# A change to a kernel

A Trainium2 kernel in Tile for eight cores. Each change is traced through the code before it is run; then its result is given, and at the end why.

## The inputs

From the reference program:

~~~python
kernel_name = 'mk_adj_resnorm_d4_adj_512_45ee3c'
~~~

The reference program's inputs, by name, type and shape, before any split over the cores:

~~~text
x: bfloat16 [2708, 512]
adj: bfloat16 [2708, 2708]
L0_gnn_W: bfloat16 [512, 512]
L0_gnn_b: bfloat16 [512]
L1_gnn_W: bfloat16 [512, 512]
L1_gnn_b: bfloat16 [512]
L2_gnn_W_stack: bfloat16 [2, 512, 1024]
L3_gnn_W: bfloat16 [8, 512, 64]
L3_gnn_b: bfloat16 [8, 64]
~~~

## The kernel

This version passes the check below.

~~~python
from concourse import bass, mybir
from concourse.replica_groups import get_cc_xor_peer_info
BF = mybir.dt.bfloat16
F32 = mybir.dt.float32
OP = mybir.AluOpType
ACT = mybir.ActivationFunctionType
AX = mybir.AxisListType
ET = mybir.EngineType
NN = 2708
D = 512
R8 = 8
Q = 113
QP = 114
QM = 112
NS = 7
NT = 3
NO = Q * NT
NP = NO * R8
GROUPS = [list(range(8))]
NK = NS * NT
NM = QM * NT * R8
NL = NN - NM
ROWS = "R p f -> S p R f"
def input_shard_spec():
    return {}
def kernel(tc, ins, outs):
    nc = tc.nc
    x_d, a_d = ins["x"], ins["adj"]
    out = outs[0]
    pid = nc.sync.partition_id()
    start = nc.s_assert_within(pid * 336, 0, 2352, skip_runtime_bounds_check_because="a core index is at most 7")
    last2 = nc.s_assert_within(
        (pid & 3) + NM + 16, 0, NN - 1, skip_runtime_bounds_check_because="a core index is at most 7")
    with (
        tc.sbuf_pool(name="sb", bufs=1) as sb,
        tc.psum_pool(name="ps", bufs=8) as ps,
        tc.manual_schedule(engines={ET.PE, ET.Pool, ET.DVE, ET.Activation, ET.SP}),
    ):
        uid = [0]
        def nm_(p):
            uid[0] += 1
            return "%s_%d" % (p, uid[0])
        def bank(shape, dt=F32):
            return ps.tile(shape, dt, tag="b", name=nm_("bk"))
        def S(shape, dt=BF, tag=None, name="t"):
            n = nm_(name)
            return sb.tile(shape, dt, tag=tag or n, name=n)
        def blk(b, n):
            return b[:, 0:n * QP].rearrange("p (a b) -> p a b", a=n)[:, :, 0:Q]
        tails = [S([128, D]) for _ in range(4)]
        nc.vector.memset(tails[0][:], 0.0)
        anat = [S([Q, NN], tag=tg) for tg in ("p0", "p1", "bigC0")]
        xtail = S([128, D])
        nc.gpsimd.memset(xtail[:], 0.0)
        xs = [S([128, NS, D], tag="bigA%d" % t) for t in range(NT)]
        xp = x_d[0:NM, :].rearrange("(p s) f -> p (s f)", s=NK)
        def tail_row(m, t):
            return m[bass.ds(last2, 1), :] if t == 2 else m[bass.ds(pid + (NM + 8 * t), 1), :]
        def load_a(rt):
            nc.sync.dma_start(
                out=anat[rt][0:QM, :],
                in_=a_d[bass.ds(start, 336), :].rearrange("(q t) c -> t q c", t=NT)[rt])
            nc.sync.dma_start(out=anat[rt][QM:Q, :], in_=tail_row(a_d, rt))
        def load_x(eng, j, s0=0, s1=NS):
            eng.dma_start(
                out=xs[j][:, s0:s1, :].rearrange("p s f -> p (s f)"),
                in_=xp[:, (NS * j + s0) * D:(NS * j + s1) * D])
        load_x(nc.scalar, 0, 0, 2)
        load_a(0)
        load_a(1)
        load_x(nc.sync, 0, 2, NS)
        load_a(2)
        load_x(nc.sync, 1, 0, 4)
        load_x(nc.sync, 1, 4, NS)
        wsl = S([64, 2, D])
        whsl, w1sl = S([128, D]), S([64, D])
        wst = ins["L2_gnn_W_stack"][:, :, :]
        nc.sync.dma_start(out=whsl[:], in_=wst.rearrange("l f e -> (l f) e")[bass.ds(pid * 128, 128), 0:D])
        nc.sync.dma_start(out=w1sl[:], in_=ins["L1_gnn_W"][bass.ds(pid * 64, 64), :])
        nc.sync.dma_start(
            out=wsl[:], in_=wst[:, bass.ds(pid * 64, 64), D:2 * D].rearrange("l f e -> f l e"))
        load_x(nc.sync, 2)
        nc.sync.dma_start(out=xtail[:NL, :], in_=x_d[NM:NN, :])
        xown = S([Q, NT, D])
        nc.sync.dma_start(
            out=xown[0:QM, :, :], in_=x_d[bass.ds(start, 336), :].rearrange("(q t) f -> q t f", t=NT))
        for t in range(NT):
            nc.sync.dma_start(out=xown[QM:Q, t, :], in_=tail_row(x_d, t))
        w0 = S([128, 4, D])
        nc.sync.dma_start(out=w0[:], in_=ins["L0_gnn_W"][:, :].rearrange("(c p) o -> p c o", p=128))
        b0, b1, b3 = S([Q, D]), S([Q, D]), S([Q, D])
        nc.sync.dma_start(out=b0[:], in_=ins["L0_gnn_b"][:].partition_broadcast(Q))
        nc.sync.dma_start(out=b1[:], in_=ins["L1_gnn_b"][:].partition_broadcast(Q))
        wh = [S([128, 4, D]) for l in range(2)]
        w3 = S([128, 4, 8, 64])
        def late_loads():
            nc.gpsimd.memset(b3[0:1, 0:1], 0.0)
            nc.sync.dma_start(
                out=b3[:], in_=ins["L3_gnn_b"][:, :].rearrange("h e -> (h e)").partition_broadcast(Q))
            for l in range(2):
                nc.sync.dma_start(out=wh[l][:], in_=wst[l, :, 0:D].rearrange("(c p) o -> p c o", p=128))
            for h in range(8):
                nc.sync.dma_start(
                    out=w3[:, :, h, :], in_=ins["L3_gnn_W"][h, :, :].rearrange("(c p) e -> p c e", p=128))
        nc.scalar.preload_act_table_set("natural_log_exp_and_others")
        ident = S([128, 128])
        nc.gpsimd.memset(ident[:], 1.0)
        nc.gpsimd.affine_select(
            out=ident[:], in_=ident[:], compare_op=OP.is_equal, fill=0.0, base=0,
            pattern=[[-1, 128]], channel_multiplier=1,
        )
        eps = S([128, 2], F32)
        nc.gpsimd.memset(eps[:, 0:1], 1e-5)
        nc.gpsimd.memset(eps[:, 1:2], 1e-8)
        atail = S([128, NT, Q])
        nc.gpsimd.memset(atail[:], 0.0)
        ptl = S([128, NT, Q])
        nc.gpsimd.memset(ptl[:], 0.0)
        for tl in tails[1:]:
            nc.gpsimd.memset(tl[:], 0.0)
        def warm(n):
            b = bank([128, 512])
            for i in range(n):
                nc.tensor.matmul(
                    b[:], lhsT=tails[0][:, 0:128], rhs=tails[0][:], start=(i == 0), stop=(i == n - 1),
                    skip_group_check=True)
        warm(10)
        at = [S([128, NS, NT, Q]) for t in range(NT)]
        deg, degm, dinv, rsum, dis, dg = (S([Q, NT], F32) for _ in range(6))
        diag = S([Q, NT, Q])
        junks = S([Q, 4, NP], tag="gt")
        def transpose_a(rt):
            av = anat[rt][:, 0:NM].rearrange("q (p s) -> q s p", s=NK)
            for t in range(NT):
                b = bank([128, 1024], BF)
                for s in range(NS):
                    nc.tensor.transpose(
                        b[:, s * QP:s * QP + Q], av[:, NT * s + t, :], ident[:Q, :Q])
                if t == 2:
                    nc.tensor.transpose(
                        b[:NL, NS * QP:NS * QP + Q], anat[rt][:, NM:NN], ident[:Q, :Q])
                    nc.vector.tensor_copy(atail[:NL, rt, :], b[:NL, NS * QP:NS * QP + Q])
                if t == 1:
                    nc.scalar.copy(at[t][:, :, rt, :], blk(b, NS))
                else:
                    nc.vector.tensor_copy(at[t][:, :, rt, :], blk(b, NS))
        def degrees(rt):
            c = slice(rt, rt + 1)
            nc.vector.tensor_scalar(
                out=junks[:, rt, 0:NN], in0=anat[rt][:], scalar1=0.0, scalar2=None,
                op0=OP.not_equal, op1=OP.add, accum_out=deg[:, c])
            nc.vector.tensor_scalar(out=degm[:, c], in0=deg[:, c], scalar1=1.0, scalar2=None, op0=OP.max)
            nc.vector.tensor_scalar(out=dg[:, c], in0=degm[:, c], scalar1=1.0, scalar2=None, op0=OP.add)
            nc.vector.tensor_scalar(
                out=diag[:, rt, :], in0=ident[:Q, :Q], scalar1=dg[:, c], scalar2=None, op0=OP.mult)
            nc.vector.reciprocal(dinv[:, c], degm[:, c])
            nc.scalar.activation(
                out=junks[:, 3, 0:NN], in_=anat[rt][:], func=ACT.Copy, accum_out=rsum[:, c])
        def agg(acc, rt, xk, xtl, ak, atl, ts, s0=0, s1=NS, first=False, last=False, fs=range(4)):
            for t in (ts if isinstance(ts, tuple) else (ts,)):
                for s in range(s0, s1) if t < NT else (0,):
                    for f in fs:
                        fsl = slice(f * 128, (f + 1) * 128)
                        lhsT = xk[t][:, s, fsl] if t < NT else xtl[:, fsl]
                        rhs = ak[t][:, s, rt, :] if t < NT else atl[:, rt, :]
                        two = isinstance(acc, list)
                        o = acc[f // 2][:, (f % 2) * Q:(f % 2) * Q + Q] if two else acc[:, f * Q:(f + 1) * Q]
                        nc.tensor.matmul(
                            o, lhsT=lhsT, rhs=rhs,
                            start=(first and s == 0 and (f % 2 == 0 if two else f == 0)),
                            stop=(last and (f % 2 == 1 if two else f == 3)), skip_group_check=True)
        def evac(acc, rt):
            g = S([128, 4, Q], tag="aggT%d" % rt)
            nc.scalar.copy(g[:].rearrange("p a b -> p (a b)"), acc[:, 0:4 * Q])
            return g
        def agg_end(acc, rt, between, *args, dve=False):
            g = S([128, 4, Q], tag="aggT%d" % rt)
            for h in range(2):
                agg(acc[h:h + 1] * 2, rt, *args, (NT - 1, NT), last=True, fs=(2 * h, 2 * h + 1))
                (nc.vector.tensor_copy if dve and h else nc.scalar.copy)(
                    g[:, 2 * h:2 * h + 2, :].rearrange("p a b -> p (a b)"), acc[h][:, 0:2 * Q])
                if h == dve:
                    between()
            return g
        def proj(g, w, p=None):
            fresh = p is None
            p = bank([Q, 512]) if fresh else p
            for f in range(4):
                rhs = w[:, f]
                o = p[:] if len(rhs.shape) == 2 else p[:].rearrange("q (r o) -> q r o", r=R8)
                nc.tensor.matmul(
                    o, lhsT=g[:, f, :], rhs=rhs, start=(fresh and f == 0), stop=(f == 3), skip_group_check=True)
            return p
        st = S([Q, NT, 6], F32)
        mv = S([Q, NT, 2], F32)
        rs = S([Q, NT], F32)
        def ln_stats(y, rt):
            nc.vector.bn_stats(out=st[:, rt, :], in_=y)
            nc.vector.bn_aggr(out=mv[:, rt, :], in_=st[:, rt, :])
        def rstd(rt):
            nc.scalar.activation(out=rs[:, rt:rt + 1], in_=mv[:, rt, 1:2], func=ACT.Ln, bias=eps[:Q, 0:1])
            nc.scalar.activation(out=rs[:, rt:rt + 1], in_=rs[:, rt:rt + 1], func=ACT.Exp, scale=-0.5)
        def norm(o, y, rt, sc=None, eng=None):
            (eng or nc.vector).tensor_scalar(
                out=o, in0=y, scalar1=mv[:, rt, 0:1],
                scalar2=(rs[:, rt:rt + 1] if sc is None else sc),
                op0=OP.subtract, op1=OP.mult)
        def ytile(rt):
            return S([Q, D], F32, tag="y%d" % rt)
        def res(which):
            return [S([Q, D], F32, tag="%s%d" % (which, rt)) for rt in range(NT)]
        def big(which):
            return [S([128, NS, D], tag="big%s%d" % (which, t)) for t in range(NT)]
        def bigT():
            return S([128, NT, R8, 4, Q], tag="gt")
        def xrow(rt):
            return S([Q, D], tag="xr%d" % rt)
        def make_xT(xr, rt):
            b = bank([128, 1024], BF)
            for f in range(4):
                nc.tensor.transpose(b[:, f * QP:f * QP + Q], xr[:, f * 128:(f + 1) * 128], ident[:Q, :Q])
            o = S([128, 4, Q], tag="xTo%d" % rt)
            nc.scalar.copy(o[:], blk(b, 4))
            return o
        def send_rows(cc, g, tl, xr, rt, sem):
            n = cc.remote_dma_broadcast_einops(
                g[rt][:], xr[0:QM, :], remote_sem=sem, repeat="R (a s) f -> S (R a) s f", sizes=dict(a=16))
            n += cc.remote_dma_broadcast_einops(
                tl[rt * 8:(rt + 1) * 8, :], xr[QM:Q, :], remote_sem=sem, repeat="R p f -> S (R p) f")
            return n
        def share_row(cc, g, tl, xr, rt, sem):
            n = send_rows(cc, g, tl, xr, rt, sem)
            cc.wait_inc(sem, n, acquire=[g[rt][:], tl[rt * 8:(rt + 1) * 8, :]])
        def send_T(cc, gT, xT, rt, sem):
            return cc.remote_dma_broadcast_einops(
                gT[:, rt, :, :, :].rearrange("p r f q -> p r (f q)"), xT[:].rearrange("p f q -> p (f q)"),
                remote_sem=sem, repeat=ROWS)
        a0 = (xs, xtail, at, atail)
        accs = {}
        def agg0(rt, j, s0=0, s1=NS, first=False):
            for s in range(s0, s1):
                k = NS * j + s
                for f in range(4):
                    nc.tensor.matmul(
                        accs[rt][:, f * Q:(f + 1) * Q], lhsT=xs[j][:, s, f * 128:(f + 1) * 128],
                        rhs=at[k % NT][:, k // NT, rt, :], start=(first and s == 0 and f == 0), stop=False,
                        skip_group_check=True)
        def fin0(rt):
            agg(accs[rt], rt, *a0, NT)
            for f in range(4):
                nc.tensor.matmul(
                    accs[rt][:, f * Q:(f + 1) * Q], lhsT=xown[:, rt, f * 128:(f + 1) * 128],
                    rhs=diag[:, rt, :], start=False, stop=(f == 3), skip_group_check=True)
            return evac(accs[rt], rt)
        g1 = big("B")
        x1 = res("ra")
        sc1 = S([Q, NT], F32)
        mfull = S([128, 2, 4, R8, 64])
        whT = S([128, R8, D], tag="bigC1")
        w1g = S([128, R8, 256], tag="pT0")
        w1T = w1g[:].rearrange("p r (c o) -> p c r o", c=4)
        cm = tc.collective(replica_groups=GROUPS, shared_outs=[g[:] for g in g1] + [tails[0][:], mfull[:], whT[:], w1g[:]], sems=5)
        cc = cm.__enter__()
        inc = []
        ys = []
        ys = {}
        def post0(rt, p):
            y = ys[rt] = ytile(rt)
            nc.vector.scalar_tensor_tensor(
                out=y[:], in0=p[:], scalar=dinv[:, rt:rt + 1], in1=b0[:], op0=OP.mult, op1=OP.add)
            nc.vector.scalar_tensor_tensor(
                out=y[:], in0=y[:], scalar=0.0, in1=xown[:, rt, :], op0=OP.max, op1=OP.add)
            ln_stats(y[:], rt)
        def post0b(rt):
            rstd(rt)
            nc.vector.tensor_tensor(out=sc1[:, rt:rt + 1], in0=rs[:, rt:rt + 1], in1=dis[:, rt:rt + 1], op=OP.mult)
            xr = xrow(rt)
            norm(xr[:], ys[rt][:], rt, sc1[:, rt:rt + 1])
            share_row(cc, g1, tails[0], xr, rt, cc.sems[rt])
        transpose_a(0)
        accs[0] = bank([128, 512])
        agg0(0, 0, 0, 1, first=True)
        transpose_a(1)
        agg0(0, 0, 1, NS)
        degrees(0)
        accs[1] = bank([128, 512])
        agg0(1, 0, 0, 4, first=True)
        transpose_a(2)
        degrees(1)
        degrees(2)
        nc.scalar.activation(out=dis[:], in_=rsum[:], func=ACT.Ln, bias=eps[:Q, 1:2])
        nc.scalar.activation(out=dis[:], in_=dis[:], func=ACT.Exp, scale=-0.5)
        agg0(1, 0, 4, NS)
        accs[2] = bank([128, 512])
        agg0(2, 0, first=True)
        pay, wsT = S([128, 768]), S([128, 2, 4, 64])
        b = bank([128, 1024], BF)
        for c in range(4):
            nc.tensor.transpose(b[:, 128 * c:128 * c + 128], whsl[:, 128 * c:128 * c + 128], ident[:])
        for c in range(4):
            nc.tensor.transpose(
                b[:, 512 + 64 * c:576 + 64 * c], w1sl[:, 128 * c:128 * c + 128], ident[:64, :64])
        nc.scalar.copy(pay[:], b[:, 0:768])
        b = bank([128, 1024], BF)
        for l in range(2):
            for e in range(4):
                nc.tensor.transpose(
                    b[:, (4 * l + e) * 64:(4 * l + e) * 64 + 64], wsl[:, l, e * 128:(e + 1) * 128], ident[:64, :64])
        nc.scalar.copy(wsT[:].rearrange("p l e o -> p (l e o)"), b[:, 0:512])
        incw = cc.remote_dma_broadcast_einops(whT[:], pay[:, 0:512], remote_sem=cc.sems[4], repeat=ROWS)
        incw += cc.remote_dma_broadcast_einops(w1g[:], pay[:, 512:768], remote_sem=cc.sems[4], repeat=ROWS)
        cc.wait_inc(cc.sems[4], incw, acquire=[whT[:], w1g[:]])
        agg0(0, 1)
        agg0(1, 1)
        agg0(0, 2)
        e0 = fin0(0)
        agg0(1, 2)
        post0(0, proj(e0, w0))
        e1 = fin0(1)
        post0b(0)
        agg0(2, 1, 0, 4)
        post0(1, proj(e1, w0))
        agg0(2, 1, 4, NS)
        msl = S([128, 2, 4, 64])
        agg0(2, 2)
        e2 = fin0(2)
        post0b(1)
        for l in range(2):
            b = bank([128, 512])
            for f in range(4):
                for e in range(4):
                    nc.tensor.matmul(
                        b[:, f * 64:(f + 1) * 64], lhsT=whT[:, 4 * l + f, e * 128:(e + 1) * 128], rhs=wsT[:, l, e, :],
                        start=(f == 0 and e == 0), stop=(f == 3 and e == 3), skip_group_check=True)
            nc.scalar.copy(msl[:, l, :, :].rearrange("p a b -> p (a b)"), b[:, 0:256])
        post0(2, proj(e2, w0))
        post0b(2)
        incm = cc.remote_dma_broadcast_einops(
            mfull[:].rearrange("p l f r o -> p (l f) r o"), msl[:].rearrange("p l f o -> p (l f) o"),
            remote_sem=cc.sems[3], repeat="R p b o -> S p b R o")
        cc.wait_inc(cc.sems[3], incm, acquire=[mfull[:]])
        late_loads()
        cm.__exit__(None, None, None)
        for rt in range(NT):
            norm(x1[rt][:], ys[rt][:], rt, eng=nc.gpsimd)
            nc.gpsimd.tensor_tensor(out=x1[rt][:], in0=x1[rt][:], in1=b1[:], op=OP.add)
        def conv(args, w, post, postb, mid=lambda i: None, end=None):
            acc = [bank([128, 512]) for _ in range(2)]
            acc.append([bank([128, 512]) for _ in range(2)])
            for rt in range(NT):
                agg(acc[rt], rt, *args, 0, first=True)
            agg(acc[0], 0, *args, 1)
            agg(acc[1], 1, *args, 1)
            agg(acc[0], 0, *args, 2)
            agg(acc[0], 0, *args, NT, last=True)
            e = evac(acc[0], 0)
            agg(acc[1], 1, *args, 2, 0, 4)
            post(0, proj(e, w))
            agg(acc[1], 1, *args, 2, 4, NS)
            agg(acc[1], 1, *args, NT, last=True)
            e = evac(acc[1], 1)
            postb(0)
            agg(acc[2], 2, *args, 1, 0, 4)
            post(1, proj(e, w))
            agg(acc[2], 2, *args, 1, 4, NS)
            mid(0)
            e = agg_end(acc[2], 2, lambda: postb(1), *args)
            if end is not None:
                end(e)
                return
            mid(1)
            post(2, proj(e, w))
            mid(2)
            postb(2)
        def qproj(l, xT, rt):
            q = S([128, 4, Q], tag="qT%d" % rt)
            b = bank([128, 512])
            for o in range(4):
                for f in range(4):
                    nc.tensor.matmul(
                        b[:, o * Q:(o + 1) * Q],
                        lhsT=mfull[:, l, f, 2 * o:2 * o + 2, :].rearrange("p r o -> p (r o)"), rhs=xT[:, f, :],
                        start=(f == 0 and o == 0), stop=(f == 3 and o == 3), skip_group_check=True)
            nc.scalar.copy(q[:].rearrange("p a b -> p (a b)"), b[:, 0:4 * Q])
            return q
        g2, g2T = big("C"), bigT()
        x2 = res("rb")
        xTo, qT, xrs, ys, inc, incT = {}, {}, {}, {}, [], []
        cm = tc.collective(
            replica_groups=GROUPS, shared_outs=[g[:] for g in g2] + [g2T[:]] + [tails[1][:]], sems=2 * NT)
        cc = cm.__enter__()
        def post1(rt, p):
            y = ys[rt] = ytile(rt)
            nc.vector.scalar_tensor_tensor(
                out=y[:], in0=p[:], scalar=dis[:, rt:rt + 1], in1=x1[rt][:], op0=OP.mult, op1=OP.add)
            ln_stats(y[:], rt)
        def post1b(rt):
            rstd(rt)
            xrs[rt] = xrow(rt)
            norm(xrs[rt][:], ys[rt][:], rt)
        def share_T(rt):
            xTo[rt] = make_xT(xrs[rt], rt)
            n = send_T(cc, gT_next, xTo[rt], rt, cc.sems[rt])
            cc.wait_inc(cc.sems[rt], n, acquire=[gT_next[:, rt, :, :, :]])
        gT_next = g2T
        def mid1(i):
            if i > 0:
                qT[i - 1] = qproj(0, xTo[i - 1], i - 1)
            if i < 2:
                share_T(i)
            if i == 1:
                share_row(cc, g2, tails[1], xrs[0], 0, cc.sems[NT])
        conv((g1, tails[0], at, atail), w1T, post1, post1b, mid1)
        def late1(k):
            if k == 1:
                share_T(2)
                return
            qT[2] = qproj(0, xTo[2], 2)
            for rt in range(1, NT):
                share_row(cc, g2, tails[1], xrs[rt], rt, cc.sems[NT + rt])
            cm.__exit__(None, None, None)
            for rt in range(NT):
                norm(x2[rt][:], ys[rt][:], rt, eng=nc.gpsimd)
        def gat(g, tl, gT, qT, w, p2tag, post, postb, late, mid=lambda i: None):
            pT = [S([128, NS, NT, Q], tag="pT%d" % t) for t in range(NT)]
            rinv = S([Q, NT], F32)
            nb = [S([Q, 10], F32, tag="nb%d" % rt) for rt in range(NT)]
            s6 = [S([Q, NT, 2], F32, tag="s6_%d" % rt) for rt in range(NT)]
            sw = [S([Q, NT, 2], F32, tag="sw_%d" % rt) for rt in range(NT)]
            cf = [S([Q, NT], F32, tag="cf%d" % rt) for rt in range(NT)]
            ps_ = [S([Q, NP], tag=tg) for tg in ("p0", "p1", p2tag)]
            parts = {}
            def scores(rt, t):
                bs = parts[rt, t] = []
                for h in range(2):
                    b = bank([Q, 512])
                    n = 4 - h
                    last = t == NT - 1 and h == 1
                    for f in range(4):
                        rhs = gT[:, t, :, f, 0:QM].rearrange("p r (a s) -> p s r a", a=16)[:, 4 * h:4 * h + n]
                        nc.tensor.matmul(
                            b[:, 0:128 * n].rearrange("p (s r a) -> p s r a", s=n, a=16), lhsT=qT[rt][:, f, :],
                            rhs=rhs, start=(f == 0), stop=(f == 3 and not last), skip_group_check=True)
                    if last:
                        for f in range(4):
                            nc.tensor.matmul(
                                b[:, 384:408].rearrange("p (t r) -> p t r", t=NT), lhsT=qT[rt][:, f, :],
                                rhs=gT[:, :, :, f, QM], start=False, stop=(f == 3), skip_group_check=True)
                        nc.vector.memset(b[:, 404:408], -1e30)
                    w_ = (408 if last else 384) if h else 512
                    k = 3 * t + 1 + h
                    nc.vector.tensor_reduce(
                        out=nb[rt][:, k:k + 1], in_=b[:, 0:w_], axis=AX.X, op=OP.max, negate=True)
                    bs.append((b, w_))
                lo = 3 * t if t else 1
                nm = nb[rt][:, 3 * t + 3:3 * t + 4]
                nc.vector.tensor_reduce(out=nm, in_=nb[rt][:, lo:3 * t + 3], axis=AX.X, op=OP.min)
            def exps(rt, t):
                bs = parts.pop((rt, t))
                nm = nb[rt][:, 3 * t + 3:3 * t + 4]
                if t == NT - 1:
                    nc.scalar.activation(
                        out=cf[rt][:], in_=nb[rt][:, 3:10:3], func=ACT.Exp, scale=-1.0, bias=nm)
                    for u in range(NT - 1):
                        pv = ps_[rt][:, 896 * u:896 * u + 896]
                        nc.vector.tensor_scalar(
                            out=pv, in0=pv, scalar1=cf[rt][:, u:u + 1], scalar2=None, op0=OP.mult)
                for h in range(2):
                    b, w_ = bs[h]
                    c0 = 896 * t + 512 * h
                    nc.scalar.activation(
                        out=ps_[rt][:, c0:c0 + w_], in_=b[:, 0:w_], func=ACT.Exp,
                        bias=nm, accum_out=s6[rt][:, t, h:h + 1])
            def sums(rt):
                nc.vector.tensor_tensor(
                    out=sw[rt][:], in0=s6[rt][:], in1=cf[rt][:].unsqueeze(2).to_broadcast([Q, NT, 2]), op=OP.mult)
                nc.vector.tensor_reduce(out=rinv[:, rt:rt + 1], in_=sw[rt][:], axis=AX.XY, op=OP.add)
                nc.vector.reciprocal(rinv[:, rt:rt + 1], rinv[:, rt:rt + 1])
            def ptrans(rt):
                p = ps_[rt]
                for t in range(NT):
                    b = bank([128, 1024], BF)
                    for s in range(NS):
                        nc.tensor.transpose(
                            b[:, s * QP:s * QP + Q], p[:, 896 * t + 128 * s:896 * t + 128 * s + 128], ident[:Q, :Q])
                    if t == NT - 1:
                        nc.tensor.transpose(b[:24, NS * QP:NS * QP + Q], p[:, 2688:2712], ident[:Q, :Q])
                    nc.vector.tensor_tensor(
                        out=pT[t][:, :, rt, :], in0=blk(b, NS), in1=at[t][:, :, rt, :], op=OP.mult)
                    if t == NT - 1:
                        nc.vector.tensor_tensor(
                            out=ptl[:24, rt, :], in0=b[:24, NS * QP:NS * QP + Q], in1=atail[:24, rt, :], op=OP.mult)
            args = (g, tl, pT, ptl)
            for k, (rt, t) in enumerate(((0, 0), (1, 0), (0, 1), (1, 1), (2, 0), (0, 2), (1, 2), (2, 1))):
                scores(rt, t)
                if k == 1 or k == 2:
                    late(k)
                exps(rt, t)
            ptrans(0)
            scores(2, 2)
            exps(2, 2)
            ptrans(1)
            acc = bank([128, 512])
            for t in range(NT):
                agg(acc, 0, *args, t, first=(t == 0))
            agg(acc, 0, *args, NT, last=True)
            e = evac(acc, 0)
            ptrans(2)
            for rt in range(NT):
                sums(rt)
            post(0, proj(e, w), rinv)
            acc = bank([128, 512])
            agg(acc, 1, *args, 0, first=True)
            postb(0)
            agg(acc, 1, *args, 1)
            mid(0)
            agg(acc, 1, *args, 2)
            agg(acc, 1, *args, NT, last=True)
            e = evac(acc, 1)
            acc = [bank([128, 512]) for _ in range(2)]
            agg(acc, 2, *args, 0, first=True)
            post(1, proj(e, w), rinv)
            agg(acc, 2, *args, 1)
            mid(1)
            e = agg_end(acc, 2, lambda: postb(1), *args, dve=True)
            mid(2)
            post(2, proj(e, w), rinv)
            postb(2)
        g3 = big("A")
        qT2 = {}
        cm2 = [None]
        def post2(rt, p, rinv):
            y = ytile(rt)
            nc.vector.scalar_tensor_tensor(
                out=y[:], in0=p[:], scalar=rinv[:, rt:rt + 1], in1=x2[rt][:], op0=OP.mult, op1=OP.add)
            xrs[rt] = S([Q, D], tag="xz%d" % rt)
            nc.vector.scalar_tensor_tensor(
                out=xrs[rt][:], in0=y[:], scalar=0.01, in1=y[:], op0=OP.mult, op1=OP.max)
        def mid2(i):
            nonlocal cc, gT_next
            if i == 0:
                gT_next = bigT()
                cm2[0] = tc.collective(
                    replica_groups=GROUPS, shared_outs=[g[:] for g in g3] + [gT_next[:]] + [tails[2][:]], sems=2 * NT)
                cc = cm2[0].__enter__()
            if i > 0:
                qT2[i - 1] = qproj(1, xTo[i - 1], i - 1)
            if i < 2:
                share_T(i)
                share_row(cc, g3, tails[2], xrs[i], i, cc.sems[NT + i])
        gat(g2, tails[1], g2T, qT, wh[0], "bigB0", post2, lambda rt: None, late1, mid2)
        qT2[1] = qproj(1, xTo[1], 1)
        def late2(k):
            if k == 1:
                share_T(2)
                return
            share_row(cc, g3, tails[2], xrs[2], 2, cc.sems[NT + 2])
            qT2[2] = qproj(1, xTo[2], 2)
            cm2[0].__exit__(None, None, None)
        x3 = [S([Q, D], tag="ra%d" % rt) for rt in range(NT)]
        ys3 = {}
        state = {}
        z1 = dict(xrs)
        def post3(rt, p, rinv):
            y = ys3[rt] = ytile(rt)
            nc.vector.scalar_tensor_tensor(
                out=y[:], in0=p[:], scalar=rinv[:, rt:rt + 1], in1=z1[rt][:], op0=OP.mult, op1=OP.add)
            nc.vector.scalar_tensor_tensor(
                out=y[:], in0=y[:], scalar=0.01, in1=y[:], op0=OP.mult, op1=OP.max)
            nc.vector.tensor_tensor(out=y[:], in0=y[:], in1=x2[rt][:], op=OP.add)
            ln_stats(y[:], rt)
        def post3b(rt):
            if rt == 0:
                state["g4"] = big("B")
                state["cm"] = tc.collective(
                    replica_groups=GROUPS, shared_outs=[g[:] for g in state["g4"]] + [tails[3][:]], sems=NT)
                state["cc"] = state["cm"].__enter__()
            c, g4 = state["cc"], state["g4"]
            rstd(rt)
            xr = xrow(rt)
            norm(xr[:], ys3[rt][:], rt)
            share_row(c, g4, tails[3], xr, rt, c.sems[rt])
        gat(g3, tails[2], gT_next, qT2, wh[1], "bigC0", post3, post3b, late2)
        state["cm"].__exit__(None, None, None)
        for rt in range(NT):
            norm(ys3[rt][:], ys3[rt][:], rt, eng=nc.gpsimd)
            nc.gpsimd.tensor_tensor(out=x3[rt][:], in0=ys3[rt][:], in1=b3[:], op=OP.add)
        g5 = [S([Q, R8, D], tag="bigC%d" % t) for t in range(NT)]
        cm5 = tc.collective(replica_groups=GROUPS, shared_outs=[g[:] for g in g5], sems=NT)
        cc = cm5.__enter__()
        w3f = w3[:].rearrange("p c h e -> p c (h e)")
        def post4(rt, p):
            y = ys[rt] = ytile(rt)
            nc.vector.tensor_tensor(out=y[:], in0=p[:], in1=x3[rt][:], op=OP.add)
            ln_stats(y[:], rt)
        def post4b(rt):
            rstd(rt)
            xrs[rt] = xrow(rt)
            norm(xrs[rt][:], ys[rt][:], rt)
        def end4(e):
            rt = NT - 1
            halves = [slice(0, 256), slice(256, 512)]
            p = [bank([Q, 512]) for _ in halves]
            st2, nmr = S([Q, 2, 6], F32), S([Q, 1], F32)
            for h, c in enumerate(halves):
                nc.tensor.matmul(
                    p[h][:, 0:256], lhsT=ident[:Q, :Q], rhs=x3[rt][:, c], start=True, stop=False,
                    skip_group_check=True)
            for h, c in enumerate(halves):
                for f in range(4):
                    nc.tensor.matmul(
                        p[h][:, 0:256], lhsT=e[:, f, :], rhs=w3f[:, f, c], start=False, stop=(f == 3),
                        skip_group_check=True)
                nc.vector.bn_stats(out=st2[:, h, :], in_=p[h][:, 0:256])
            nc.vector.bn_aggr(out=mv[:, rt, :], in_=st2[:])
            rstd(rt)
            nc.vector.scalar_tensor_tensor(
                out=nmr[:], in0=mv[:, rt, 0:1], scalar=-1.0, in1=rs[:, rt:rt + 1], op0=OP.mult, op1=OP.mult)
            xrs[rt] = xrow(rt)
            norm(xrs[rt][:, halves[0]], p[0][:, 0:256], rt)
            nc.scalar.activation(
                out=xrs[rt][:, halves[1]], in_=p[1][:, 0:256], func=ACT.Identity, bias=nmr[:],
                scale=rs[:, rt:rt + 1])
        conv((state["g4"], tails[3], at, atail), w3f, post4, post4b, end=end4)
        for arm in tc.SwitchCoreId([ET.Pool, ET.SP]):
            lg = arm.logical
            if lg % 8:
                to = get_cc_xor_peer_info(lg, lg % 8, node_id_4=arm.node_id_4)
                for t in range(NT):
                    cc.remote_dma(
                        g5[t][:, lg % 8, :], xrs[t][:], remote_sem=cc.sems[t], pid=to.peer_pid,
                        routing_id=to.peer_routing_id, dma_engine_mask=to.peer_dma_mask)
            else:
                n = sum(
                    bin(get_cc_xor_peer_info(lg + r, r, node_id_4=arm.node_id_4).peer_dma_mask).count("1")
                    for r in range(1, R8))
                cc.wait_entry_barrier(synchronizes=[g[:] for g in g5])
                for t in range(NT):
                    cc.wait_inc(cc.sems[t], n, acquire=[g5[t][:]])
                for t in range(NT):
                    om = out[0:NM, :].rearrange("(r q t) f -> t q r f", r=R8, t=NT)[t]
                    n = min(R8, NL - R8 * t)
                    ot = out[NM + R8 * t:NM + R8 * t + n, :].unsqueeze(0)
                    nc.sync.dma_start(out=om[:, 0, :], in_=xrs[t][0:QM, :])
                    nc.sync.dma_start(out=ot[:, 0, :], in_=xrs[t][QM:Q, :])
                    nc.sync.dma_start(out=om[:, 1:, :], in_=g5[t][0:QM, 1:, :])
                    nc.sync.dma_start(out=ot[:, 1:, :], in_=g5[t][QM:Q, 1:n, :])
        cm5.__exit__(None, None, None)
~~~

## The check

Each version is built for the chip and then run in the instruction-level simulator with its race detector on. The run must end, and the outputs must be finite and agree with the reference within bounds. A version can fail by a data race, a semaphore race, a deadlock, NaN or inf, wrong values, a read of memory that it has not written, or a refusal by the build. The simulator fills memory that was never written with NaN and refuses most reads of bytes that still belong to an earlier tile. Tile gives a tile its slot at its first write; tiles of one tag take their slots in the order in which the code first writes them, while other ready work may be reordered; a deadlock over slots is found when the kernel is built.

## Change 1, to the kernel above

~~~diff
--- before.py
+++ after.py
@@ -161,14 +161,14 @@
                 for s in range(s0, s1) if t < NT else (0,):
                     for f in fs:
                         fsl = slice(f * 128, (f + 1) * 128)
-                        lhsT = xk[t][:, s, fsl] if t < NT else xtl[:, fsl]
-                        rhs = ak[t][:, s, rt, :] if t < NT else atl[:, rt, :]
+                        lhsT = xk[t][:, s, fsl] if t < NT else xtl[32 * f:32 * f + 32, fsl]
+                        rhs = ak[t][:, s, rt, :] if t < NT else atl[32 * f:32 * f + 32, rt, :]
                         two = isinstance(acc, list)
                         o = acc[f // 2][:, (f % 2) * Q:(f % 2) * Q + Q] if two else acc[:, f * Q:(f + 1) * Q]
                         nc.tensor.matmul(
                             o, lhsT=lhsT, rhs=rhs,
                             start=(first and s == 0 and (f % 2 == 0 if two else f == 0)),
-                            stop=(last and (f % 2 == 1 if two else f == 3)), skip_group_check=True)
+                            stop=(last and (f % 2 == 1 if two else f == 3)), skip_group_check=True, tile_position=((32 * f, 0) if t == NT else None))
         def evac(acc, rt):
             g = S([128, 4, Q], tag="aggT%d" % rt)
             nc.scalar.copy(g[:].rearrange("p a b -> p (a b)"), acc[:, 0:4 * Q])
~~~

### Trace

1. The diff has one hunk, in `agg`, and three changed places.
   - `lhsT` for `t == NT` becomes `xtl[32 * f:32 * f + 32, fsl]`, touching `xtail` and `tails[0..3]`.
   - `rhs` for `t == NT` becomes `atl[32 * f:32 * f + 32, rt, :]`, touching `atail` and `ptl`.
   - The matmul gains `tile_position=(32 * f, 0)` for `t == NT` and `None` otherwise. Outputs stay in the accumulators' PSUM banks. No tag, semaphore or tile size changes.

2. Operand shapes. For f = 0 the slices are partitions 0:32, for f = 1 32:64, for f = 2 64:96, for f = 3 96:128. Stationary is [32, 128], moving is [32, 113], output [128, 113]. Start partitions 0/32/64/96 match the row positions given, the output starts at partition 0, and both operands are bf16 in SBUF. The Trainium skill (TensorE) allows row tiles at these starts, with the tile position matching the operands' start partitions. No refusal follows from these shapes.

3. Are the newly sliced rows written? `nc.vector.memset(tails[0][:], 0.0)`, the Pool loop over `tails[1:]`, and the memsets of `xtail`, `atail` and `ptl` each cover all 128 partitions. Rows 32:128 therefore hold zero, and NaN or unwritten memory is excluded.

4. Do rows 32:128 hold the tail data? NL = 2708 - 112·3·8 = 20. The writers are `xtail[:NL, :]`, `atail[:NL, rt, :]`, `ptl[:24, rt, :]` and `tl[rt * 8:(rt + 1) * 8, :]`, which for rt = 0, 1, 2 reaches rows 0:24. No line copies any of them to 32, 64 or 96. Before the change, every f contracted all 128 rows, so the 20 tail nodes reached all four feature blocks. After it, f = 0 still sums rows 0:32 and is complete, while f = 1, 2, 3 add 0·0. Features 128..511 of every aggregation lose nodes 2688..2707. In layer 0 only the diagonal term through `xown` still reaches those nodes. This is a value fault in every `agg` call with `t == NT`.

5. Which banks do the four row tiles write? In `fin0(0)` the call is `agg(accs[0], 0, *a0, NT)`, and `accs[0]` is a single [128, 512] fp32 bank. The outputs are columns 0:113, 113:226, 226:339 and 339:452 of that one bank, on all four quadrants. The four matmuls are issued back to back: (0,0), (32,0), (64,0), (96,0). Each uses a different 32-row group.

6. Does anything order those writes? The Trainium skill (TensorE) says matmuls of distinct row groups run concurrently, starting about 4 ns apart, whereas 113 columns stream for far longer. The Trainium skill (PSUM) states that different row tiles cannot access one PSUM bank at the same time, that software must synchronise them, and that disjoint columns of the bank do not help. All four are on the tensor queue; Tile gives two TensorE instructions queue order only, which does not suffice across row tiles. The code places no wait or other instruction between iterations of `for f in fs`. So the f = 0 and f = 1 writes overlap in one bank: a bank conflict.

7. Other call sites. `conv` ends rt 0 and 1 with `agg(acc[0], 0, *args, NT, last=True)` and its twin, again four row tiles in one bank. `agg_end` passes `acc[h:h + 1] * 2` with fs = (0, 1), then (2, 3): row tiles 0 and 32, then 64 and 96, as neighbours in one bank acc[h]. `gat` repeats both forms. Every layer has the conflict.

8. Do the accumulation flags break? For `t == NT`, `first` is never passed, so start is False. Earlier matmuls have set the bits for all four column blocks on all quadrants, so the tail adds. The stop flag falls on f == 3, or f % 2 == 1 in the list form, as before. That suspicion closes.

9. Slots and semaphores: `bank`, `S`, every `wait_inc` count and every send are unchanged, so neither a deadlock nor a semaphore race arises from this hunk.

10. Forecast by order: the bank conflict between neighbouring row tiles first occurs in `fin0(0)`, in the first layer, and follows from fixed issue order. The lost tail contributions of step 4 are also certain, but show only when outputs are compared after the run. The race detector should stop the run first, with wrong values as the second possibility.

Verdict before the run: it fails with a data race (chance of passing: 3 in 100).

### Result

The version failed with a data race.

~~~text
concourse.bass_interp.WorkerRaceCondition: Worker process crashed during simulation: 1 (exit code 1), 2 (exit code 1), 3 (exit code 1), 4 (exit code 1), 5 (exit code 1), 6 (exit code 1), 7 (exit code 1), 8 (exit code 1)
Worker 1 raised bass_rust.PsumBankConflict: PSUM bank conflict (core 0): PE WRITE(bk_55_231) and the earlier PE WRITE(bk_55_231) both use PSUM bank 2, partitions 0-31, and nothing orders them: the earlier instruction is PE instruction #522 and engine PE is only synchronized with PE instructions through #240. PSUM collision: two Tensor Engine matmuls from different row tiles (stationary operands at SBUF partitions 0 and 32, tiling mode 32x128) write the same PSUM bank quadrant (partitions 0-127 and 0-127) without ordering. The PE array runs different row tiles of one tiling mode concurrently; o [cut]
Prior Instruction I-505 :  PE Matmult out=[dt.float32@bk_55_231_set:[[512, 128], [1, 113]]] in=[dt.bfloat16@t_25_157_set:[[339, 32], [1, 113]], dt.bfloat16@t_8_112_set:[[512, 32], [1, 128]]] start_tensor_calc=False stop_tensor_calc=False tile_size=(32, 128) tile_position=(0, 0) ldweights=False  layer=timed_kernel
Current Instruction I-506 :  PE Matmult out=[dt.float32@bk_55_231_set+113:[[512, 128], [1, 113]]] in=[dt.bfloat16@t_25_157_set+10848:[[339, 32], [1, 113]], dt.bfloat16@t_8_112_set+16512:[[512, 32], [1, 128]]] start_tensor_calc=False stop_tensor_calc=False tile_size=(32, 128) tile_position=(32, 0) ldweights=False  layer=timed_kernel
Prior Instruction Traceback:
File "kernel.py", line 316, in kernel
e0 = fin0(0)
File "kernel.py", line 249, in fin0
agg(accs[rt], rt, *a0, NT)
File "kernel.py", line 168, in agg
nc.tensor.matmul(
~~~

## Why change 1 failed

Another version passed the same check. Against the failing version:

~~~diff
--- before.py
+++ after.py
@@ -80,7 +80,8 @@
         nc.sync.dma_start(
             out=wsl[:], in_=wst[:, bass.ds(pid * 64, 64), D:2 * D].rearrange("l f e -> f l e"))
         load_x(nc.sync, 2)
-        nc.sync.dma_start(out=xtail[:NL, :], in_=x_d[NM:NN, :])
+        for g in range(NT):
+            nc.sync.dma_start(out=xtail[32 * g:32 * g + NL, :], in_=x_d[NM:NN, :])
         xown = S([Q, NT, D])
         nc.sync.dma_start(
             out=xown[0:QM, :, :], in_=x_d[bass.ds(start, 336), :].rearrange("(q t) f -> q t f", t=NT))
@@ -114,6 +115,8 @@
         nc.gpsimd.memset(eps[:, 1:2], 1e-8)
         atail = S([128, NT, Q])
         nc.gpsimd.memset(atail[:], 0.0)
+        atail3 = S([128, Q])
+        nc.gpsimd.memset(atail3[:], 0.0)
         ptl = S([128, NT, Q])
         nc.gpsimd.memset(ptl[:], 0.0)
         for tl in tails[1:]:
@@ -140,6 +143,7 @@
                     nc.tensor.transpose(
                         b[:NL, NS * QP:NS * QP + Q], anat[rt][:, NM:NN], ident[:Q, :Q])
                     nc.vector.tensor_copy(atail[:NL, rt, :], b[:NL, NS * QP:NS * QP + Q])
+                    nc.vector.tensor_copy(atail3[32 * rt:32 * rt + NL, :], b[:NL, NS * QP:NS * QP + Q])
                 if t == 1:
                     nc.scalar.copy(at[t][:, :, rt, :], blk(b, NS))
                 else:
@@ -161,22 +165,32 @@
                 for s in range(s0, s1) if t < NT else (0,):
                     for f in fs:
                         fsl = slice(f * 128, (f + 1) * 128)
-                        lhsT = xk[t][:, s, fsl] if t < NT else xtl[32 * f:32 * f + 32, fsl]
-                        rhs = ak[t][:, s, rt, :] if t < NT else atl[32 * f:32 * f + 32, rt, :]
+                        lhsT = xk[t][:, s, fsl] if t < NT else xtl[:, fsl]
+                        rhs = ak[t][:, s, rt, :] if t < NT else atl[:, rt, :]
                         two = isinstance(acc, list)
                         o = acc[f // 2][:, (f % 2) * Q:(f % 2) * Q + Q] if two else acc[:, f * Q:(f + 1) * Q]
                         nc.tensor.matmul(
                             o, lhsT=lhsT, rhs=rhs,
                             start=(first and s == 0 and (f % 2 == 0 if two else f == 0)),
-                            stop=(last and (f % 2 == 1 if two else f == 3)), skip_group_check=True, tile_position=((32 * f, 0) if t == NT else None))
+                            stop=(last and (f % 2 == 1 if two else f == 3)), skip_group_check=True)
+        def agg_tails(accs, xtl):
+            for f in range(4):
+                for rt in range(NT):
+                    r = slice(32 * rt, 32 * rt + 32)
+                    acc = accs[rt]
+                    o = (acc[f // 2][:, (f % 2) * Q:(f % 2) * Q + Q] if isinstance(acc, list)
+                         else acc[:, f * Q:(f + 1) * Q])
+                    nc.tensor.matmul(
+                        o, lhsT=xtl[r, f * 128:(f + 1) * 128], rhs=atail3[r, :], start=False, stop=False,
+                        skip_group_check=True, tile_position=(32 * rt, 0))
         def evac(acc, rt):
             g = S([128, 4, Q], tag="aggT%d" % rt)
             nc.scalar.copy(g[:].rearrange("p a b -> p (a b)"), acc[:, 0:4 * Q])
             return g
-        def agg_end(acc, rt, between, *args, dve=False):
+        def agg_end(acc, rt, between, *args, dve=False, tail=True):
             g = S([128, 4, Q], tag="aggT%d" % rt)
             for h in range(2):
-                agg(acc[h:h + 1] * 2, rt, *args, (NT - 1, NT), last=True, fs=(2 * h, 2 * h + 1))
+                agg(acc[h:h + 1] * 2, rt, *args, (NT - 1, NT) if tail else NT - 1, last=True, fs=(2 * h, 2 * h + 1))
                 (nc.vector.tensor_copy if dve and h else nc.scalar.copy)(
                     g[:, 2 * h:2 * h + 2, :].rearrange("p a b -> p (a b)"), acc[h][:, 0:2 * Q])
                 if h == dve:
@@ -222,15 +236,18 @@
             o = S([128, 4, Q], tag="xTo%d" % rt)
             nc.scalar.copy(o[:], blk(b, 4))
             return o
-        def send_rows(cc, g, tl, xr, rt, sem):
+        def send_rows(cc, g, tl, xr, rt, sem, ng):
             n = cc.remote_dma_broadcast_einops(
                 g[rt][:], xr[0:QM, :], remote_sem=sem, repeat="R (a s) f -> S (R a) s f", sizes=dict(a=16))
-            n += cc.remote_dma_broadcast_einops(
-                tl[rt * 8:(rt + 1) * 8, :], xr[QM:Q, :], remote_sem=sem, repeat="R p f -> S (R p) f")
+            for k in range(ng):
+                n += cc.remote_dma_broadcast_einops(
+                    tl[32 * k + rt * 8:32 * k + (rt + 1) * 8, :], xr[QM:Q, :], remote_sem=sem,
+                    repeat="R p f -> S (R p) f")
             return n
-        def share_row(cc, g, tl, xr, rt, sem):
-            n = send_rows(cc, g, tl, xr, rt, sem)
-            cc.wait_inc(sem, n, acquire=[g[rt][:], tl[rt * 8:(rt + 1) * 8, :]])
+        def share_row(cc, g, tl, xr, rt, sem, ng=1):
+            n = send_rows(cc, g, tl, xr, rt, sem, ng)
+            cc.wait_inc(sem, n, acquire=[g[rt][:]] + [
+                tl[32 * k + rt * 8:32 * k + (rt + 1) * 8, :] for k in range(ng)])
         def send_T(cc, gT, xT, rt, sem):
             return cc.remote_dma_broadcast_einops(
                 gT[:, rt, :, :, :].rearrange("p r f q -> p r (f q)"), xT[:].rearrange("p f q -> p (f q)"),
@@ -246,7 +263,6 @@
                         rhs=at[k % NT][:, k // NT, rt, :], start=(first and s == 0 and f == 0), stop=False,
                         skip_group_check=True)
         def fin0(rt):
-            agg(accs[rt], rt, *a0, NT)
             for f in range(4):
                 nc.tensor.matmul(
                     accs[rt][:, f * Q:(f + 1) * Q], lhsT=xown[:, rt, f * 128:(f + 1) * 128],
@@ -276,7 +292,7 @@
             nc.vector.tensor_tensor(out=sc1[:, rt:rt + 1], in0=rs[:, rt:rt + 1], in1=dis[:, rt:rt + 1], op=OP.mult)
             xr = xrow(rt)
             norm(xr[:], ys[rt][:], rt, sc1[:, rt:rt + 1])
-            share_row(cc, g1, tails[0], xr, rt, cc.sems[rt])
+            share_row(cc, g1, tails[0], xr, rt, cc.sems[rt], NT)
         transpose_a(0)
         accs[0] = bank([128, 512])
         agg0(0, 0, 0, 1, first=True)
@@ -313,6 +329,7 @@
         agg0(0, 1)
         agg0(1, 1)
         agg0(0, 2)
+        agg_tails(accs, xtail)
         e0 = fin0(0)
         agg0(1, 2)
         post0(0, proj(e0, w0))
@@ -351,20 +368,19 @@
                 agg(acc[rt], rt, *args, 0, first=True)
             agg(acc[0], 0, *args, 1)
             agg(acc[1], 1, *args, 1)
-            agg(acc[0], 0, *args, 2)
-            agg(acc[0], 0, *args, NT, last=True)
+            agg_tails(acc, args[1])
+            agg(acc[0], 0, *args, 2, last=True)
             e = evac(acc[0], 0)
             agg(acc[1], 1, *args, 2, 0, 4)
             post(0, proj(e, w))
-            agg(acc[1], 1, *args, 2, 4, NS)
-            agg(acc[1], 1, *args, NT, last=True)
+            agg(acc[1], 1, *args, 2, 4, NS, last=True)
             e = evac(acc[1], 1)
             postb(0)
             agg(acc[2], 2, *args, 1, 0, 4)
             post(1, proj(e, w))
             agg(acc[2], 2, *args, 1, 4, NS)
             mid(0)
-            e = agg_end(acc[2], 2, lambda: postb(1), *args)
+            e = agg_end(acc[2], 2, lambda: postb(1), *args, tail=False)
             if end is not None:
                 end(e)
                 return
@@ -579,7 +595,7 @@
             rstd(rt)
             xr = xrow(rt)
             norm(xr[:], ys3[rt][:], rt)
-            share_row(c, g4, tails[3], xr, rt, c.sems[rt])
+            share_row(c, g4, tails[3], xr, rt, c.sems[rt], NT)
         gat(g3, tails[2], gT_next, qT2, wh[1], "bigC0", post3, post3b, late2)
         state["cm"].__exit__(None, None, None)
         for rt in range(NT):
~~~

The added `tile_position=((32 * f, 0) if t == NT else None)` and the 32-row slices make the four tail matmuls of one `agg` call four different row tiles. `fin0(0)` sends all four into the single bank `accs[0]`. I-505 is f = 0 at tile position (0, 0), columns 0:113. I-506 is f = 1 at (32, 0), columns 113:226, the printed `+113`. Both cover partitions 0-127 of PSUM bank 2. The earlier is PE instruction #522, while PE is synchronized only through #240.

The deciding rule stands in the message and in the Trainium skill (PSUM): different row tiles of one tiling mode may not write one bank × quadrant at once, and software must order them. Disjoint columns did not save the pair. In the original kernel the same tail matmuls took all 128 rows, so there was only one row tile.

The repair restores full-height operands in `agg` and adds `agg_tails`, whose row tile is `32 * rt` and whose accumulator is `accs[rt]`. Row tile and accumulator are thus paired, so no bank receives two different 32-row tiles. That is a cure. The copies in `xtail`, `atail3` and the `ng` sends supply data at rows 32 and 64.

The fault is real on trn2 as well: the skill reports a measured error 1004 at four or more fp32 columns per matmul, and here there are 113.

The trace in hindsight. Step 6 decided it, with step 5's four column ranges in one bank; the message names the very pair, I-505 and I-506, in `fin0(0)`. It settles that, between different row tiles of one tiling mode in one bank quadrant, queue order on PE and disjoint columns give no protection in the checker. The later sites of step 7 were not run. Step 4's second fault, the 20 tail nodes lost for features 128..511, was not run either, since the run stopped first. The code supports it: apart from the zero memsets, the writers filled only rows 0:24. The passing version does not have it: `xtail` and the `NT` sends fill rows at 32 and 64, `atail3[32 * rt:32 * rt + NL, :]` holds the matching adjacency, and the `gat` tails are contracted over all rows again.

To carry over. When matmuls are packed into row tiles, list the PSUM bank of each: matmuls of different row tiles of one tiling mode that write the same quadrants need different banks or an explicit ordering, and each row group needs its own copy of the operand data.
